# A change to a kernel

A Trainium2 kernel in Tile. Each change is traced through the code before it is run; then its result is given, and at the end why.

## The kernel

This version passes the check below. Parts that the changes do not touch are left out, as marked.

~~~python
from contextlib import ExitStack
import concourse.bass as bass
import concourse.tile as tile
from concourse import mybir
F32 = mybir.dt.float32
F32R = mybir.dt.float32r
BF16 = mybir.dt.bfloat16
I32 = mybir.dt.int32
AF = mybir.ActivationFunctionType
OP = mybir.AluOpType
AX = mybir.AxisListType
ET = mybir.EngineType
ds = bass.ds
PSUM = bass.MemoryType.PSUM
DRAM = bass.MemoryType.DRAM
P = 128
S = 14
D = 256
H = 4
F = 64
ZW = H * (F + 1)
# ... lines 22 to 27 left out
NEG = -1000.0
BIG = 1e30
# ... lines 30 to 40 stand in the diff
    return bass.AP(tensor=ap.tensor, offset=ap.offset + offset, ap=dims)
def group_starts(nsub):
    return list(range(0, nsub, S)) + [nsub]
def gnn(ctx, tc, io, N, E):
    nc = tc.nc
    NSUB = -(-E // P)
    gs = group_starts(NSUB)
    G = len(gs) - 1
    KT = max(1, sum(t >= NSUB - 24 for t in gs[1:-1]))
    GU = NSUB // S
    GB = min(XB_FROM, G)
    NB = -(-N // P)
    NW = (NB + 1) * P
    SP_ = S * P
    def groups(g):
        return range(gs[g], gs[g + 1])
    def rows(t):
        return min(P, E - t * P)
    const = ctx.enter_context(tc.tile_pool(name="const", bufs=1))
    dram = ctx.enter_context(tc.tile_pool(name="dram", bufs=1, space=DRAM))
# ... lines 61 to 65 left out
    dl_tab = dram.tile([NSUB, P], BF16, name="dl_tab")
    nc.scalar.preload_act_table_set("natural_log_exp_and_others")
    src_sb = const.tile([P, NSUB], I32, name="src_sb")
    n0 = gs[1]
# ... lines 70 to 77 stand in the diff
    nc.scalar.dma_start(gf_i, io["gfl"].partition_broadcast(P))
    consts = const.tile([P, 2 * P + 1], F32, name="consts")
    nc.scalar.dma_start(consts, io["consts"])
# ... lines 81 to 96 stand in the diff
    nc.vector.memset(ones3, 1.0)
    gf = const.tile([P, 2 * G], F32, name="gf")
    nc.vector.tensor_copy(gf, gf_i)
    first, last = gf[:, :G], gf[:, G:]
    dloc = const.tile([P, NSUB], F32, name="dloc")
    pen_f = const.tile([P, NSUB + 1], F32, name="pen_f")
    RG = 10
    parts = [(0, 1)] + [(a, min(a + RG, GU)) for a in range(1, GU, RG)]
    parts = [(gs[a], gs[b], first[:, a:b]) for a, b in parts if b <= GU]
    parts += [(gs[g], gs[g + 1], first[:, g:g + 1]) for g in range(GU, G)]
    vio = const.tile([P, 2 * len(parts) + 8], F32, name="vio")
# ... lines 108 to 114 left out
        c0, c1, firsts = parts[r]
# ... lines 116 to 120 left out
    def order(r, pool):
        c0, c1, _ = parts[r]
# ... lines 123 to 187 left out
    def tables(psum, wk):
        nc.vector.memset(negs, -BIG)
        nc.vector.tensor_scalar(gout, gf_i[:1, :G], float(N - P), None, op0=OP.min)
        nc.vector.tensor_copy(oidx, fpart[:, G - KT:])
        v0 = 2 * len(parts)
        dg = wk.tile([P, G], F32, tag="hw", name="dg")
        if G > 1:
            nc.vector.tensor_sub(dg[:, :G - 1], first[:, 1:], first[:, :G - 1])
            nc.vector.tensor_scalar(dg[:, :G - 1], dg[:, :G - 1], float(P), None, op0=OP.is_gt)
            nc.vector.tensor_reduce(vio[:, v0:v0 + 1], dg[:, :G - 1], axis=AX.X, op=OP.max)
        if G > KT:
            nc.vector.tensor_scalar(vio[:, v0 + 1:v0 + 2], first[:, G - KT - 1:G - KT], float(N - P), None,
                                    op0=OP.is_gt)
        nc.vector.tensor_scalar(vio[:, v0 + 2:v0 + 3], first[:, G - 1:], float(N - P), None, op0=OP.is_lt)
        nc.vector.tensor_scalar(dg[:, :G], nbs, float(P), None, op0=OP.is_gt)
        nc.vector.tensor_reduce(vio[:, v0 + 3:v0 + 4], dg[:, :G], axis=AX.X, op=OP.max)
        vsum = wk.tile([P, 1], F32, tag="vsum", name="vsum")
        nc.vector.tensor_reduce(vsum, vio, axis=AX.X, op=OP.add)
        nc.sync.dma_start(wc[:, :, :D], io["W_h"].rearrange("(k p) f -> p k f", p=P))
        att = wk.tile([P, 2, D], F32, tag="tt", name="att", bufs=1)
        nc.sync.dma_start(att, io["att"].partition_broadcast(P).rearrange("p (a f) -> p a f", a=2))
        yield
        yield
        ws = wk.tile([P, D], F32, tag="ag", name="ws")
        for k in range(2):
            for a in range(2):
                nc.vector.tensor_mul(ws, wc[:, k, :D], att[:, a, :])
                nc.vector.tensor_reduce(wc[:, k, D + a * H:D + (a + 1) * H],
                                        ws.rearrange("p (h f) -> p h f", h=H), axis=AX.X, op=OP.add)
        yield
        ones_m = wk.tile([P, P], F32, tag="mk", name="ones_m")
        nc.vector.memset(ones_m, 1.0 / D)
        nc.vector.memset(wc[:, :, WX - 1:], 1.0 / D)
        pm = psum.tile([P, WX - 1], F32, tag="pt", name="pm")
        for k in range(2):
            nc.tensor.matmul(pm, ones_m, wc[:, k, :WX - 1], start=(k == 0), stop=(k == 1))
        yield
        for k in range(2):
            nc.vector.tensor_sub(wc[:, k, :WX - 1], wc[:, k, :WX - 1], pm)
        pv = psum.tile([1, 1], F32, tag="pt", name="pv")
        nc.tensor.matmul(pv, vsum, ones_m[:, :1], start=True, stop=True)
        yield
        tf = wk.tile([1, 1], F32, tag="vsum", name="tf")
        nc.vector.tensor_scalar(tf, pv, 0.0, None, op0=OP.is_gt)
        nc.vector.tensor_copy(trips, tf)
    def break_columns():
        h = NSUB // 2
        for c0, c1 in ((1, h), (h, NSUB)):
            nc.vector.tensor_tensor(pen_f[:, c0:c1], dloc[:, c0:c1], dloc[:, c0 - 1:c1 - 1], op=OP.not_equal)
            nc.vector.tensor_scalar(pen_f[:, c0:c1], pen_f[:, c0:c1], -BIG, None, op0=OP.mult)
            yield
        nc.vector.memset(pen_f[:, :GU * S].rearrange("p (g s) -> p g s", s=S)[:, :, 0], -BIG)
        for g in range(GU, G):
            nc.vector.memset(pen_f[:, gs[g]:gs[g] + 1], -BIG)
        nc.vector.memset(pen_f[:, NSUB:], -BIG)
    def break_rows(psum, wk):
        gi = wk.tile([P, 2], I32, tag="gi", name="gi", bufs=1)
        nc.vector.memset(gi, -(1 << 20))
        nc.sync.dma_start(gi[:G, :1], io["gfl"][:G].unsqueeze(1))
        if G > 1:
            nc.sync.dma_start(gi[1:G, 1:], io["gfl"][G:2 * G - 1].unsqueeze(1))
        fl = wk.tile([P, 2, G], F32, tag="fl", name="fl", bufs=1)
        whole = dloc[:, :GU * S].rearrange("p (g s) -> p g s", s=S)
        for c, e in ((0, 0), (1, S - 1)):
            nc.vector.tensor_copy(fl[:, c, :GU], whole[:, :, e])
            for g in range(GU, G):
                t = gs[g] if c == 0 else gs[g + 1] - 1
                nc.vector.tensor_copy(fl[:, c, g:g + 1], dloc[:, t:t + 1])
        pr = psum.tile([P, 2, P], F32, tag="pt", name="pr")
        for c in range(2):
            nc.tensor.transpose(pr[:G, c, :], fl[:, c, :], ident)
        yield
        gf2 = wk.tile([P, 2], F32, tag="gf2", name="gf2", bufs=1)
        nc.vector.tensor_copy(gf2, gi)
        fx = wk.tile([P, P + 1], F32, tag="fx", name="fx", bufs=1)
        lx = wk.tile([P, P + 1], F32, tag="lx", name="lx", bufs=1)
        nc.vector.memset(fx[:G, P:], BIG)
        nc.vector.tensor_copy(fx[:G, :P], pr[:G, 0])
        nc.vector.tensor_sub(lx[:G, :1], gf2[:G, 1:], gf2[:G, :1])
        nc.vector.tensor_copy(lx[:G, 1:], pr[:G, 1])
        yield
        pen = wk.tile([P, 3, P + 1], F32, tag="pen", name="pen", bufs=1)
        nc.vector.memset(pen[:G], 0.0)
        nc.vector.tensor_tensor(pen[:G, 0], fx[:G], lx[:G], op=OP.not_equal)
        nc.vector.tensor_tensor(pen[:G, 1, :P], lx[:G, 1:], lx[:G, :P], op=OP.not_equal)
        nc.vector.tensor_tensor(pen[:G, 2, :P], fx[:G, 1:], fx[:G, :P], op=OP.not_equal)
        nc.vector.tensor_scalar(pen[:G], pen[:G], -BIG, None, op0=OP.mult)
        nc.sync.dma_start(pen_tab, pen[:G].rearrange("g a p -> g (a p)"))
    def place_rows(t0, psum, wk):
        w = min(P, NSUB - t0)
# ... lines 278 to 283 stand in the diff
    def rsqrt_steps(out, var, tmp):
        nc.scalar.activation(out, var, AF.Ln, bias=eps_c)
        nc.scalar.activation(out, out, AF.Exp, scale=-0.5)
        yield
        nc.vector.tensor_mul(tmp, out, out)
        yield
        nc.vector.scalar_tensor_tensor(tmp, var, LN_EPS, tmp, op0=OP.add, op1=OP.mult)
        yield
        nc.vector.tensor_scalar(tmp, tmp, -0.5, 1.5, op0=OP.mult, op1=OP.add)
        yield
        nc.vector.tensor_mul(out, out, tmp)
    def weave(*steps):
        todo = list(steps)
        while todo:
# ... lines 298 to 312 left out
        for _ in finish_steps(o, ag, h, rstd, pool):
            pass
    def finish_steps(o, ag, h, rstd, pool):
# ... lines 316 to 321 left out
        nc.vector.tensor_tensor(t.rearrange("p (h f) -> p h f", f=F), ag[:, :, :F],
                                rd.unsqueeze(2).to_broadcast([P, H, F]), op=OP.mult)
        yield
        nc.vector.scalar_tensor_tensor(t, h, rstd, t, op0=OP.mult, op1=OP.add)
# ... lines 326 to 331 left out
        next(steps)
        yield
        weave(steps)
        nc.vector.scalar_tensor_tensor(rs[:, 1:], mv[:, :1], -1.0, rs[:, :1], op0=OP.mult, op1=OP.mult)
        nc.scalar.activation(o, t, AF.Identity, bias=rs[:, 1:], scale=rs[:, :1])
# ... lines 337 to 343 stand in the diff
    cs = list(zip(cuts, cuts[1:]))
    stat = stage.enter_context(tc.tile_pool(name="stat", bufs=1))
    def mlp(hw, h2_dst, pool, pps, parts_=(None,)):
        w = len(parts_) * P
        p1 = pps.tile([P, 2, w], F32, tag="pt", name="p1")
        r1 = pool.tile([P, 2, w], F32, tag="r1", name="r1", bufs=1)
        for m in range(2):
# ... lines 351 to 369 stand in the diff
            if part is not None:
                part(p2[:, :, cols_])
    def part_stats(g, pool):
        def part(p2):
            mk = pool.tile([P, P], F32, tag="mk", name="mk")
            nc.vector.tensor_scalar(mk, iota_r, nbs[:, g:g + 1], None, op0=OP.is_lt)
# ... lines 376 to 386 left out
        xg = gp.tile([P, 2, D], F32, tag="xg", name="xg")
# ... lines 388 to 391 left out
        pt = pe.tile([P, 2, D], F32, tag="pe", name="pt")
# ... lines 393 to 406 left out
        nc.vector.tensor_tensor(d, m_, m.unsqueeze(2).to_broadcast([P, 2, w]), op=OP.subtract)
        nc.vector.tensor_mul(d, d, d)
        nc.vector.tensor_tensor(d, d, n_.unsqueeze(1).to_broadcast([P, 2, w]), op=OP.mult)
        nc.vector.tensor_add(d, d, q_)
        nc.vector.tensor_reduce(v, d, axis=AX.X, op=OP.add)
    def stats_early(pool, wk):
# ... lines 413 to 416 left out
        if SG > 0:
            rn = pool.tile([P, 1], F32, name="st_rn")
            nc.vector.tensor_reduce(en[:, :1], nbs[:, :SG], axis=AX.X, op=OP.add)
# ... lines 420 to 425 left out
    def stats_of_groups(mv, mp):
# ... lines 427 to 429 left out
        merge(mean, var, ST["es"], ST["em"], ST["eq"], ST["en"], 1.0 / N, ST["dif"])
        nc.vector.tensor_scalar(var, var, 1.0 / N, 0.0, op0=OP.mult, op1=OP.max)
# ... lines 432 to 460 stand in the diff
                nc.vector.tensor_add(hw[:, :, 0], hw[:, :, 0], old)
            if g + 1 < G:
                end = nc.values_load(span_i[:1, g:g + 1], engines=[ET.DVE], min_val=0, max_val=P - 1,
                                     skip_runtime_bounds_check_because="the value is clamped")
                new = wk.tile([P, 2], F32, tag="carry", name="carry")
                nc.vector.tensor_scalar(new, pT[:, :, ds(end, 1)].rearrange("p k o -> p (k o)"), keep0[:, g:g + 1],
                                        None, op0=OP.mult)
# ... lines 468 to 474 stand in the diff
            if g < two and g % 2 == 0:
                HW[g + 1] = wk.tile([P, 2, 2 * P], F32, tag="hw", name="hw")
                yield from totals(g, acc, xw, HW[g + 1][:, :, :P])
                return
            hw = HW.pop(g, None)
            if hw is None:
                hw = wk.tile([P, 2, P], F32, tag="hw", name="hw1")
                yield from totals(g, acc, xw, hw)
                both = [g]
# ... lines 484 to 492 stand in the diff
            xw = wk.tile([P, D], F32, tag="xw", name="xw", bufs=3)
            nc.sync.dma_start(xw, io["x"][ds(base, P)])
            return xw
        def first_table():
            b_bc = be_bc.unsqueeze(1).to_broadcast([P, TB, D])
            whole = N // (TB * P) * TB * P
            todo = [(r0, r0 + TB * P, P, TB) for r0 in range(0, whole, TB * P)]
            for r0 in range(whole, N, P):
                todo.append((r0, min(r0 + P, N), min(P, N - r0), 1))
            loaded = []
            wide = pen_f.shape[1] >= TB * D
            for i in range(len(todo) + LEAD):
                if i < len(todo):
                    a0, a1, n, b = todo[i]
                    if wide and i % (LEAD + 1) == 0:
                        xr = pen_f[:, :TB * D].rearrange("p (b d) -> p b d", b=TB)
                    else:
                        xr = gp.tile([P, TB, D], F32, tag="xr", name="xr", bufs=LEAD + (not wide))
                    xr = xr[:n, :b]
                    nc.sync.dma_start(xr, io["x"][a0:a1].rearrange("(p b) d -> p b d", p=n))
                    loaded.append(xr)
                if i >= LEAD:
                    a0, a1, n, b = todo[i - LEAD]
                    xr = loaded.pop(0)
# ... lines 517 to 526 stand in the diff
            for t in range(t0, t1):
# ... lines 528 to 554 stand in the diff
        PT, XG, HL = {}, {}, {}
        def fetch(k):
            g, j0, w = pairs_[k]
            XG[k] = gp.tile([P, 2, D], F32, tag="xg", name="xg")
            for i in range(w):
                t = gs[g] + j0 + i
                nc.gpsimd.indirect_dma_start(
                    out=XG[k][:, i, :], out_offset=None, in_=io["x"] if g < GB else xb_tab,
                    in_offset=bass.IndirectOffsetOnAxis(ap=src_sb[:, t:t + 1], axis=0))
        def features(k):
            g, j0, w = pairs_[k]
            pt = PT[k] = pe.tile([P, 2, D], F32, tag="pe", name="pt")
            if g < GB:
                nc.tensor.matmul(pt[:, :w], ones3, bias3[:, :w], start=True, stop=False)
            for i in range(w):
                nc.tensor.matmul(pt[:, i, :], EA.pop(gs[g] + j0 + i), we_sb, start=not g < GB, stop=(not g < GB or i == w - 1))
# ... lines 571 to 581 left out
        def add_up(k):
            g, j0, w = pairs_[k]
            n = gs[g + 1] - gs[g]
            if j0 == 0:
                ACC[g] = pg.tile([P, 2, D], F32, tag="acc", name="acc")
            hl = HL.pop(k)
            for i in range(w):
                nc.tensor.matmul(ACC[g].rearrange("p a d -> p (a d)"), OH[g][:, j0 + i],
                                 hl[:, i].rearrange("p a d -> p (a d)"), start=(j0 + i == 0), stop=(j0 + i == n - 1))
        K = len(pairs_)
        firsts_ = [k for k in range(K) if pairs_[k][1] == 0]
        lasts_ = [k for k in range(K) if k + 1 == K or pairs_[k + 1][1] == 0]
        TG = max(0, min(G - 3, GB + len(parts) + 2))
        with tc.manual_schedule(engines={ET.DVE, ET.PE, ET.Activation, ET.SP}):
            def run(gen):
                for _ in gen:
# ... lines 598 to 629 stand in the diff
                    if g == GB - 1:
# ... lines 631 to 639 stand in the diff
                    if 1 <= k:
# ... lines 641 to 669 stand in the diff
                    step(rest)
                if g >= GB:
                    step(checks)
                if k < K and g == TG and pairs_[k][1] == 0:
                    while step(side):
# ... lines 675 to 694 stand in the diff
        nc.sync.dma_start(io["h2T"].rearrange("(k p) n -> p k n", p=P), h2T)
    def middle(h2T, stats, ahead=()):
        with ExitStack() as st:
            mp = st.enter_context(tc.tile_pool(name="mp", bufs=1))
            BB = CH // P
            yp = st.enter_context(tc.tile_pool(name="yp", bufs=2))
            zp = st.enter_context(tc.tile_pool(name="zp", bufs=1))
            sm = st.enter_context(tc.tile_pool(name="sm", bufs=3))
            pz = st.enter_context(tc.tile_pool(name="pz", bufs=4, space=PSUM))
# ... lines 704 to 725 left out
            def relus(ci, k):
# ... lines 727 to 729 left out
                nc.scalar.activation(M["hn", ci][:, k, :c1 - c0], h2T[:, k, c0:c1], AF.Relu,
                                     bias=sh[:, k:k + 1], scale=sc[:, k:k + 1])
# ... lines 732 to 749 left out
            def products(ci):
# ... lines 751 to 753 left out
                for b in range((c1 - c0) // P):
                    if b % 2 == 0:
                        qs.append(pz.tile([P, 2, 4 * P], F32, tag="pz", name="q"))
# ... lines 757 to 762 left out
            def tables_out(ci):
# ... lines 764 to 781 left out
                for q, j, n in two:
# ... lines 783 to 786 left out
                    for b in range(n):
                        nc.scalar.activation(zt[:, j + b, :ZW].rearrange("p (h f) -> p h f", f=F + 1)[:, :, :F],
                                             q[:, b, :D].rearrange("p (h f) -> p h f", f=F), AF.Copy,
                                             scale=rr[:, j + b:j + b + 1])
                for z0, z1 in ((c0, min(c1, N // P * P)), (max(c0, N // P * P), min(c1, N))):
                    if z1 > z0:
                        b0, n = (z0 - c0) // P, min(P, z1 - z0)
# ... lines 794 to 805 left out
            with tc.manual_schedule(engines={ET.DVE, ET.PE, ET.Activation, ET.SP}):
# ... lines 807 to 819 left out
                for i in range(nch + 3):
# ... lines 821 to 834 left out
                    if i in late and todo:
                        load(todo.pop(0))
# ... lines 837 to 840 left out
    stage.close()
    with ExitStack() as st:
        one = st.enter_context(tc.tile_pool(name="one2", bufs=1))
        ring = one.tile([P, RING * S, ZR], F32, name="ring")
        ohp = st.enter_context(tc.tile_pool(name="ohp2", bufs=2))
# ... lines 846 to 856 stand in the diff
        for i in range(3):
            d_ = one.tile([H, P + 1], F32, name=f"down{i}")
# ... lines 859 to 861 left out
            downs.append(d_)
            ups.append(u_)
        T = {"slot": 0}
        def size(g):
            return gs[g + 1] - gs[g]
# ... lines 867 to 880 left out
        def loads(g):
# ... lines 882 to 888 left out
            T["dlb", g], T["edw", g] = dlb, edw
        def load_pen(g):
# ... lines 891 to 893 left out
            T["pen", g] = pen
        def load_h(g):
            base = nc.values_load(gf_i[:1, g:g + 1], engines=[ET.SP], min_val=0, max_val=N - 1,
                                  skip_runtime_bounds_check_because=IN_RANGE)
            hw = wk.tile([P, 2, P], F32, tag="hw", name="hw2")
            nc.sync.dma_start(hw, hT_tab.rearrange("(k p) n -> p k n", p=P)[:, :, ds(base, P)])
# ... lines 900 to 910 stand in the diff
            nc.scalar.copy(by_head(brk, g), pen_f[:, gs[g]:gs[g + 1]].unsqueeze(1).to_broadcast([P, H, n]))
            nc.scalar.copy(brk[:, H * n:H * n + 1], negs)
# ... lines 913 to 919 stand in the diff
                    yield
                nc.tensor.matmul(pd[:, j].rearrange("p h c -> p (h c)"), ohT[:, j * P:(j + 1) * P],
# ... lines 922 to 934 stand in the diff
            nc.vector.tensor_tensor_scan(out[:, :n], T["brk", g][:, :n], v[:, :n], -BIG, op0=OP.add, op1=OP.max)
        def scan_back(out, v, g):
            n = H * size(g)
            nc.vector.tensor_tensor_scan(out[:, :n][:, ::-1], T["brk", g][:, 1:n + 1][:, ::-1], v[:, :n][:, ::-1],
                                         -BIG, op0=OP.add, op1=OP.max)
        def logits(g):
            n = H * size(g)
            e = wk.tile([P, S * H], F32, tag="e", name="e")
            v = wk.tile([P, S * H], F32, tag="v", name="v")
            nc.vector.tensor_reduce(by_edge(e, g), T.pop(("pd", g))[:, :size(g)], axis=AX.X, op=OP.add)
            nc.vector.tensor_add(by_edge(e, g), by_edge(e, g), T["zg", g][:, :, ZW:])
            nc.vector.scalar_tensor_tensor(e[:, :n], e[:, :n], SLOPE, e[:, :n], op0=OP.mult, op1=OP.max)
            nc.vector.tensor_scalar(v[:, :n], e[:, :n], 0.0, NEG, op0=OP.is_equal, op1=OP.mult)
            nc.vector.tensor_add(v[:, :n], v[:, :n], e[:, :n])
            run = wk.tile([P, S * H], F32, tag="run", name="run")
# ... lines 950 to 956 stand in the diff
        def rows_between(g):
            pen, tr = T.pop(("pen", g)), T.pop(("tr", g))
            down, up = downs[g % 3], ups[g % 3]
            nc.vector.tensor_tensor_scan(down[:, 1:], pen[:, 1, :P], tr[:, 0], down[:, :1], op0=OP.add, op1=OP.max)
            nc.vector.tensor_tensor_scan(up[:, :P][:, ::-1], pen[:, 2, :P][:, ::-1], tr[:, 1][:, ::-1], -BIG,
                                         op0=OP.add, op1=OP.max)
            both = wk.tile([H, 2, P], F32, tag="both", name="both")
            nc.vector.tensor_add(both[:, 0], down[:, :P], pen[:, 0, :P])
# ... lines 965 to 972 stand in the diff
        def maxima(g):
            n, w = H * size(g), size(g)
            top, bk, v = T.pop(("top", g)), T.pop(("bk", g)), T.pop(("v", g))
            ends = by_head(top, g)[:, :, 0:w:w - 1]
            nc.vector.tensor_tensor(ends, ends, bk.rearrange("p c h -> p h c"), op=OP.max)
            run = wk.tile([P, S * H], F32, tag="run2", name="run2")
            scan_on(run, top, g)
# ... lines 980 to 986 stand in the diff
                dm = wk.tile([1, H], F32, tag="dm", name="dm")
                nc.vector.tensor_tensor(dm, bk[:1, 0], by_head(m, g)[:1, :, 0], op=OP.subtract)
                nc.scalar.activation(dm, dm, AF.Exp)
                T["dm", g] = dm
            T.pop(("brk", g))
        def weigh(g, j0, w):
            n = size(g)
            if j0 == 0:
                T["acc", g] = pa.tile([P, H, F + 1], F32, tag="acc", name="acc2")
            y = yp.tile([P, 2, H, F + 1], F32, tag="y", name="y")
            nc.vector.tensor_tensor(
                y[:, :w], T["zg", g][:, j0:j0 + w, :ZW].rearrange("p s (h f) -> p s h f", f=F + 1),
                by_edge(T["ex", g], g)[:, j0:j0 + w].unsqueeze(3).to_broadcast([P, w, H, F + 1]), op=OP.mult)
            for i in range(w):
                nc.tensor.matmul(T["acc", g].rearrange("p h f -> p (h f)"), T["oh", g][:, j0 + i, :],
                                 y[:, i].rearrange("p h f -> p (h f)"), start=(j0 + i == 0), stop=(j0 + i == n - 1))
        def carry(g):
            acc = T["acc", g]
# ... lines 1005 to 1021 left out
            yield from finish_steps(o, T.pop(("acc", g)), px, T.pop(("edw", g))[:, EW - 1:], wk)
# ... lines 1023 to 1038 left out
        def run(gen):
            for _ in gen:
                pass
        def step(queue):
            while queue:
                if next(queue[0], True) is None:
                    return
                queue.pop(0)
        with tc.manual_schedule(engines={ET.DVE, ET.PE, ET.Activation, ET.SP}):
# ... lines 1048 to 1057 left out
            for i in range(G + 2):
                work = summed(i)
                units = [(g, *u) for g in work for u in pairs(g)]
                hots = [onehots(g) for g in summed(i + 1)]
                outs = [leave(g) for g in summed(i - 1) if ("acc", g) in T]
# ... lines 1063 to 1077 left out
                def some(k, parts=True):
                    for _ in range(min(k, len(units))):
                        weigh(*units.pop(0))
                        if parts:
                            next(parts_, None)
                if i == G - 1 and i > turn + 1:
                    for j in range(len(units)):
                        some(1)
                        if j % 2:
                            step(outs)
                        else:
                            step(hots)
                    while outs or hots:
                        step(outs)
                        step(hots)
                    logits(i)
                    out = [leave(g) for g in work]
                    step(out)
                    step(out)
                    rows_between(i)
                    step(out)
                    continue
# ... lines 1100 to 1106 stand in the diff
                for g in among([i - 1] if i <= turn else []):
                    rows_between(g)
                if i < G:
                    logits(i)
# ... lines 1111 to 1132 stand in the diff
            lo_f = one.tile([P, 1], F32, name="lo_f")
            lo_i = one.tile([P, 1], I32, name="lo_i")
            b_f = one.tile([P, 1], F32, name="b_f")
            nc.vector.memset(b_f, 0.0)
            with tc.For_i(0, NB, 1):
                nc.vector.tensor_scalar(lo_f, b_f, float(N - P), None, op0=OP.min)
                nc.vector.tensor_copy(lo_i, lo_f)
                nc.vector.tensor_scalar(b_f, b_f, float(P), None, op0=OP.add)
                base = nc.values_load(lo_i[:1], engines=[ET.SP, ET.Activation], min_val=0, max_val=N - P,
                                      skip_runtime_bounds_check_because="the value is a minimum with the bound")
                body(lo_f, base)
    def edge_columns(t, lo_f, pool):
# ... lines 1145 to 1148 left out
        dl = pool.tile([P, 1], F32, tag="s_dl", name="s_dl")
        nc.vector.tensor_copy(dl, dc_)
        nc.vector.tensor_sub(dl, dl, lo_f)
        oh = pool.tile([P, P], F32, tag="s_oh", name="s_oh")
        nc.vector.tensor_scalar(oh, iota_r, dl, None, op0=OP.is_equal)
        return sc_, oh
    def slow_first(h2T, lo_f, base):
        with ExitStack() as st:
            pool = st.enter_context(tc.tile_pool(name="sl0", bufs=1))
            pps = st.enter_context(tc.tile_pool(name="sl0p", bufs=1, space=PSUM))
            tot = pool.tile([P, D], F32, name="tot")
            nc.vector.memset(tot, 0.0)
            with tc.For_i(0, NSUB, 1) as t:
                sc_, oh = edge_columns(t, lo_f, pool)
# ... lines 1163 to 1166 left out
                acc = pps.tile([P, D], F32, name="s_acc")
# ... lines 1168 to 1171 left out
            pT = pps.tile([P, 2, P], F32, tag="pt", name="s_pT")
# ... lines 1173 to 1178 left out
    def slow_second(lo_f, base):
        with ExitStack() as st:
            pool = st.enter_context(tc.tile_pool(name="sl1", bufs=1))
            pps = st.enter_context(tc.tile_pool(name="sl1p", bufs=1, space=PSUM))
# ... lines 1183 to 1196 left out
            def logits(t):
                sc_, oh = edge_columns(t, lo_f, pool)
# ... lines 1199 to 1203 left out
                ohT = pool.tile([P, P], BF16, tag="s_ohT", name="s_ohT")
                nc.vector.tensor_scalar(ohT, dbc, fp, None, op0=OP.is_equal)
                pd = pps.tile([P, H, 3], F32, tag="s_pd", name="s_pd")
# ... lines 1207 to 1215 left out
            with tc.For_i(0, NSUB, 1) as t:
                zg, oh, ohT, v = logits(t)
# ... lines 1218 to 1261 left out
    with tc.For_i(0, redo, 1):
        with tc.tile_pool(name="tab_s", bufs=1) as ts_:
# ... lines 1264 to 1270 left out
def kernel(**inputs):
# ... lines 1272 to 1275 left out
    x, src, dst, ea = a["x"], a["src"], a["dst"], a["edge_attr_128"]
    N, E = x.shape[0], src.shape[0]
    NSUB = -(-E // P)
    starts = group_starts(NSUB)
    EP = NSUB * P
# ... lines 1281 to 1291 left out
    eap = np.zeros((EP, P), ea.dtype)
# ... lines 1293 to 1318 left out
    io = {k[3:]: nc.dram_tensor(k, v.shape, mybir.dt.from_np(v.dtype), kind="ExternalInput").ap()
          for k, v in arrays.items()}
    io["out"] = nc.dram_tensor("out", (N, D), F32, kind="ExternalOutput").ap()
    for k, s in kernel.debug.items():
        io[k] = nc.dram_tensor("out_" + k, s, F32, kind="ExternalOutput").ap()
# ... lines 1324 to 1327 left out
kernel.debug = {}
~~~

## The check

Each version is built for the chip and then run in the instruction-level simulator with its race detector on. The run must end, and the outputs must be finite and agree with the reference within bounds. A version can fail by a data race, a semaphore race, a deadlock, NaN or inf, wrong values, a read of memory that it has not written, or a refusal by the build. The simulator fills memory that was never written with NaN and refuses most reads of bytes that still belong to an earlier tile. Tile gives a tile its slot at its first write; tiles of one tag take their slots in the order in which the code first writes them, while other ready work may be reordered; a deadlock over slots is found when the kernel is built.

## Change 1, to the kernel above

~~~diff
--- before.py
+++ after.py
@@ -30,17 +30,19 @@
 XB_FROM = 8
 TB = 4
 LEAD = 2
+LOOK = 3
 RING = 5
 YB = 8
-SHORT = 9
+SHORT = 7
 XTB = 4
-FIRST = 256
+FIRST = 384
 CH = 512
 IN_RANGE = "the value is an id of a node, which the kinds of inputs bound"
 def dram_view(ap, offset, dims):
     return bass.AP(tensor=ap.tensor, offset=ap.offset + offset, ap=dims)
 def group_starts(nsub):
     return list(range(0, nsub, S)) + [nsub]
+DBG=[0]
 def gnn(ctx, tc, io, N, E):
     nc = tc.nc
     NSUB = -(-E // P)
@@ -70,8 +72,6 @@
     nc.sync.dma_start(src_sb[:, :n0], io["src_p"][:, :n0])
     we_sb = const.tile([P, D], F32, name="we_sb")
     nc.scalar.dma_start(we_sb, io["W_edge"])
-    be_row = const.tile([1, D], F32, name="be_row")
-    nc.scalar.dma_start(be_row, io["b_edge"])
     be_bc = const.tile([P, D], F32, name="be_bc")
     nc.scalar.dma_start(be_bc, io["b_edge"].rearrange("o d -> (o d)").partition_broadcast(P))
     gf_i = const.tile([P, 2 * G], I32, name="gf_i")
@@ -81,16 +81,17 @@
     ident = consts[:, :P]
     iota_r = consts[:, P:2 * P]
     iota_c = consts[:, 2 * P:2 * P + 1]
-    be3 = const.tile([1, 3, D], BF16, name="be3")
-    br = const.tile([1, D], F32, name="br")
-    nc.vector.tensor_copy(be3[:, 0], be_row)
-    nc.vector.tensor_sub(br, be_row, be3[:, 0])
-    nc.vector.tensor_copy(be3[:, 1], br)
-    nc.vector.tensor_sub(be3[:, 2], br, be3[:, 1])
     bias3 = const.tile([3, 2, D], BF16, name="bias3")
-    for c in range(3):
-        for i in range(2):
-            nc.scalar.dma_start(bias3[c:c + 1, i], be3[:, c])
+    def bias_rows(row):
+        be3 = row[:1, :3 * D // 2].bitcast(BF16).rearrange("p (c d) -> p c d", c=3)
+        br = row[:1, 2 * D:3 * D]
+        nc.vector.tensor_copy(be3[:, 0], be_bc[:1])
+        nc.vector.tensor_sub(br, be_bc[:1], be3[:, 0])
+        nc.vector.tensor_copy(be3[:, 1], br)
+        nc.vector.tensor_sub(be3[:, 2], br, be3[:, 1])
+        for c in range(3):
+            for i in range(2):
+                nc.scalar.dma_start(bias3[c:c + 1, i], be3[:, c])
     nil = const.tile([P, 1, 1], F32, name="nil")
     nc.vector.memset(nil, 0.0)
     ones3 = const.tile([3, P], BF16, name="ones3")
@@ -278,6 +279,7 @@
         pr = psum.tile([P, P], F32, tag="pt", name="pr2")
         nc.tensor.transpose(pr[:w], dloc[:, t0:t0 + w], ident)
         yield
+        yield
         pb = wk.tile([P, P], BF16, tag="pb", name="pb")
         nc.scalar.copy(pb[:w], pr[:w])
         nc.sync.dma_start(dl_tab[t0:t0 + w], pb[:w])
@@ -337,7 +339,7 @@
     stage = ExitStack()
     tab = stage.enter_context(tc.tile_pool(name="tab", bufs=1))
     h2T = tab.tile([P, 2, NW], F32, name="h2T")
-    eap = stage.enter_context(tc.tile_pool(name="eap", bufs=2))
+    eap = stage.enter_context(tc.tile_pool(name="eap", bufs=3))
     cuts = [0] + [min(c0, NB * P) for c0 in range(FIRST, NB * P + CH, CH)]
     if cuts[-1] - cuts[-2] > P:
         cuts.insert(-1, cuts[-1] - P)
@@ -346,25 +348,27 @@
     def mlp(hw, h2_dst, pool, pps, parts_=(None,)):
         w = len(parts_) * P
         p1 = pps.tile([P, 2, w], F32, tag="pt", name="p1")
+        print('DBGp1',DBG[0],p1.name if hasattr(p1,'name') else p1)
         r1 = pool.tile([P, 2, w], F32, tag="r1", name="r1", bufs=1)
         for m in range(2):
             for k in range(2):
                 nc.tensor.matmul(p1[:, m, :], w1_sb[:, k, m * P:(m + 1) * P], hw[:, k, :w],
                                  start=(k == 0), stop=(k == 1))
-            yield
+            yield 1 if m == 0 else 4
         for m in range(2):
             nc.scalar.activation(r1[:, m, :], p1[:, m, :], AF.Relu, bias=b1_c[:, m:m + 1])
-        yield
         p2 = pps.tile([P, 2, w], F32, tag="pt", name="p2")
+        print('DBGp2',DBG[0])
         for m in range(2):
             for k in range(2):
                 nc.tensor.matmul(p2[:, m, :], w2_sb[:, k, m * P:(m + 1) * P], r1[:, k, :],
                                  start=(k == 0), stop=(k == 1))
-            yield
+            yield 1 if m == 0 else 4
         for i, part in enumerate(parts_):
             if i:
-                yield
+                yield 1
             cols_ = slice(i * P, (i + 1) * P)
+            print('DBGpart',DBG[0],i)
             for m in range(2):
                 nc.scalar.activation(h2_dst(m, i), p2[:, m, cols_], AF.Identity, bias=b2_c[:, m:m + 1])
             if part is not None:
@@ -432,29 +436,23 @@
         nc.vector.tensor_add(mean, mean, b2_c)
     AHEAD = []
     with ExitStack() as st:
-        gp = st.enter_context(tc.tile_pool(name="gp", bufs=14))
+        gp = st.enter_context(tc.tile_pool(name="gp", bufs=11))
         ldp = st.enter_context(tc.tile_pool(name="ldp", bufs=1))
         wk = st.enter_context(tc.tile_pool(name="wk", bufs=2))
-        hlp = st.enter_context(tc.tile_pool(name="hlp", bufs=4))
-        ohp = st.enter_context(tc.tile_pool(name="ohp", bufs=2))
-        pi = st.enter_context(tc.tile_pool(name="pi", bufs=1, space=PSUM))
-        pe = st.enter_context(tc.tile_pool(name="pe", bufs=4, space=PSUM))
+        hlp = st.enter_context(tc.tile_pool(name="hlp", bufs=6))
+        ohp = st.enter_context(tc.tile_pool(name="ohp", bufs=3))
+        pe = st.enter_context(tc.tile_pool(name="pe", bufs=5, space=PSUM))
         pg = st.enter_context(tc.tile_pool(name="pg", bufs=2, space=PSUM))
         pps = st.enter_context(tc.tile_pool(name="pps", bufs=1, space=PSUM))
-        carried, turned = [None], set()
-        row0 = pi.tile([P, 3 * P], F32, name="row0")
-        iota_p = row0[:, :P]
-        nc.vector.tensor_copy(iota_p, iota_r)
+        carried = [None]
         def totals(g, acc, xw, hw):
             ag = wk.tile([P, D], F32, tag="ag", name="ag")
             nc.vector.scalar_tensor_tensor(ag, xw, opem[:, g:g + 1], acc[:, 1], op0=OP.mult, op1=OP.add)
             nc.vector.tensor_add(ag, ag, acc[:, 0])
-            yield
-            pT = row0[:, P:].rearrange("p (k n) -> p k n", k=2)
+            pT = acc[:, 0].rearrange("p (k n) -> p k n", k=2)
             for k in range(2):
                 nc.tensor.transpose(pT[:, k, :], ag[:, k * P:(k + 1) * P], ident)
-            yield
-            turned.add(g)
+            yield 3
             nc.scalar.copy(hw, pT)
             old = carried[0]
             if old is not None:
@@ -468,7 +466,6 @@
                 if old is not None:
                     nc.vector.scalar_tensor_tensor(new, old, whole0[:, g:g + 1], new, op0=OP.mult, op1=OP.add)
                 carried[0] = new
-            yield
         HW = {}
         def flush(g, acc, xw):
             two = G - G % 2 - 2
@@ -484,9 +481,12 @@
             else:
                 yield from totals(g, acc, xw, hw[:, :, P:])
                 both = [g - 1, g]
+            yield -1
             bases = [nc.values_load(gf_i[:1, q:q + 1], engines=[ET.Activation], min_val=0, max_val=N - 1,
                                     skip_runtime_bounds_check_because=IN_RANGE) for q in both]
             yield from mlp(hw, lambda m, i: h2T[:, m, ds(bases[i], P)], wk, pps, [part_stats(q, wk) for q in both])
+            if len(both) > 1:
+                room[0] = 3
         def window(g):
             base = nc.values_load(gf_i[:1, g:g + 1], engines=[ET.SP], min_val=0,
                                   max_val=N - 1, skip_runtime_bounds_check_because=IN_RANGE)
@@ -517,10 +517,10 @@
                     nc.vector.tensor_tensor(xr, xr, b_bc[:n, :b], op=OP.add)
                     nc.sync.dma_start(xb_tab[a0:a1].rearrange("(p b) d -> p b d", p=n), xr)
                 yield
-        def pieces(m):
-            t0, t1 = gs[2 * m], gs[min(2 * m + 2, G)]
-            ea_t = eap.tile([P, 2 * SP_], F32, tag="ea", name="ea_t")
-            cuts = [0, 2, 8, t1 - t0] if m == 0 else [0, t1 - t0]
+        def pieces(g):
+            t0, t1 = gs[g], gs[g + 1]
+            ea_t = eap.tile([P, SP_], F32, tag="ea", name="ea_t")
+            cuts = [0, 2, 8, t1 - t0] if g == 0 else [0, t1 - t0]
             for c0, c1 in zip(cuts, cuts[1:]):
                 if c1 > c0:
                     nc.sync.dma_start(ea_t[:, c0 * P:c1 * P], io["eaT"][:, (t0 + c0) * P:(t0 + c1) * P])
@@ -528,27 +528,32 @@
                 EA[t] = ea_t[:, (t - t0) * P:(t - t0 + 1) * P]
         def ahead():
             c0 = AHEAD[-1][1] if AHEAD else 0
-            c1 = max([c for c in cuts if c0 <= c <= c0 + SP_], default=c0)
+            c1 = max([c for c in cuts if c0 <= c <= c0 + SP_ // 2], default=c0)
             if c1 > c0:
-                xa = eap.tile([P, 2 * SP_], F32, tag="ea", name="ea_x")
+                xa = eap.tile([P, SP_], F32, tag="ea", name="ea_x")
                 xa = xa[:, :2 * (c1 - c0)].rearrange("p (k n) -> p k n", k=2)
                 nc.sync.dma_start(xa, io["xT"].rearrange("(k p) n -> p k n", p=P)[:, :, c0:c1])
                 AHEAD.append((c0, c1, xa))
         def hot(g):
             n = gs[g + 1] - gs[g]
-            OH[g] = ohp.tile([P, S, P], F32R, tag="oh", name="oh")
+            oh = OH[g] = ohp.tile([P, S, P], F32R, tag="oh", name="oh")
+            if g == 0:
+                nc.vector.tensor_tensor(oh[:, :n], iota_r.unsqueeze(1).to_broadcast([P, n, P]),
+                                        dloc[:, gs[g]:gs[g] + n].unsqueeze(2).to_broadcast([P, n, P]), op=OP.is_equal)
+                return
+            for i in range(n):
+                nc.scalar.activation(oh[:, i], iota_r, AF.Square, bias=dloc[:, gs[g] + i:gs[g] + i + 1], scale=-1.0)
+                if i % 3 == 2:
+                    yield
             h = (n + 1) // 2
             for c0, c1 in ((0, h), (h, n)):
                 if c1 > c0:
-                    dl = dloc[:, gs[g] + c0:gs[g] + c1]
-                    nc.vector.tensor_tensor(OH[g][:, c0:c1], iota_p.unsqueeze(1).to_broadcast([P, c1 - c0, P]),
-                                            dl.unsqueeze(2).to_broadcast([P, c1 - c0, P]), op=OP.is_equal)
+                    nc.scalar.activation(oh[:, c0:c1], oh[:, c0:c1].bitcast(F32), AF.Relu, bias=1.0, scale=-2.0)
                 yield
         def zeros():
             for c0 in range(0, NW, 640):
                 nc.scalar.copy(h2T[:, :, c0:min(c0 + 640, NW)], nil.to_broadcast([P, 2, min(640, NW - c0)]))
-                if c0 % 1280:
-                    yield
+                yield
         pairs_ = [(g, j0, min(2, gs[g + 1] - gs[g] - j0)) for g in range(G) for j0 in range(0, gs[g + 1] - gs[g], 2)]
         EA, OH, ACC, XW = {}, {}, {}, {}
         early = stats_early(stat, wk)
@@ -598,32 +603,45 @@
                     pass
             run(positions(0, ldp))
             pieces(0)
+            bias_rows(gp.tile([P, TB * D], F32, tag="xr", name="row", bufs=LEAD))
             run(hot(0))
             load_rest()
             XW[0] = window(0)
+            if G > 1:
+                pieces(1)
             side = [positions(r, ldp) for r in range(1, len(parts))]
             rest = [first_table()]
             checks = [order(r, ldp) for r in range(len(parts))]
-            hots, flushes, final = iter(()), [], []
+            hots, active, extras, room = iter(()), [], [], [0]
             fill = zeros()
-            extras = [place_rows(t0, pps, wk) for t0 in range(0, NSUB, P)]
-            for f in (0, 1):
-                if f < K:
-                    fetch(f)
-                    features(f)
+            for f in range(min(LOOK, K)):
+                fetch(f)
+                features(f)
             def step(queue):
                 while queue:
                     if next(queue[0], True) is None:
                         return True
                     queue.pop(0)
                 return False
+            def drive(k, hurry):
+                for a in list(active):
+                    if k >= a[0] and (a[2] > 0 or active[0] is a):
+                        a[2] = next(a[1], 0)
+                        if a[2] == 0:
+                            active.remove(a)
+                        else:
+                            a[0] = k + (1 if hurry else abs(a[2]))
+                            if a[2] < 0:
+                                a[2] = -1
             for k in range(K + 2):
+                DBG[0]=k
                 g = pairs_[min(k, K - 1)][0]
+                hurry = g >= G - 2
                 if k < K and pairs_[k][1] == 0:
                     hots = hot(g + 1) if g + 1 < G else iter(())
-                    if g % 2 == 0 and g + 2 < G:
-                        pieces(g // 2 + 1)
-                    elif g % 2 == 0:
+                    if g + 2 < G:
+                        pieces(g + 2)
+                    else:
                         ahead()
                     if g + 1 < G:
                         XW[g + 1] = window(g + 1)
@@ -631,9 +649,9 @@
                         while step(rest):
                             pass
                 j = k - firsts_[g] if k < K else 99
-                if k + 2 < K:
-                    fetch(k + 2)
-                    features(k + 2)
+                if k + LOOK < K:
+                    fetch(k + LOOK)
+                    features(k + LOOK)
                 if k < K:
                     sums(k)
                     upper(k)
@@ -641,29 +659,27 @@
                         lower(k - 1)
                 elif k == K:
                     lower(k - 1)
-                fresh = k - 2 in lasts_
                 if k >= 2:
                     add_up(k - 2)
                     if k - 2 in lasts_:
-                        run(fill)
                         gg = pairs_[k - 2][0]
-                        flushes.append(flush(gg, ACC.pop(gg), XW.pop(gg)))
-                        if gg == G - 1:
-                            final.append(flushes[-1])
-                        if gg > TG and extras:
-                            flushes.append(extras.pop(0))
+                        active.append([k + (1 if hurry else 4), flush(gg, ACC.pop(gg), XW.pop(gg)), 1])
                 if k == min(2, K - 1):
                     places_rest()
-                if j >= 3:
+                if k == (31 if G > 8 else 1):
+                    run(fill)
+                elif 2 <= k < 31 and k % 3:
+                    next(fill, None)
+                if j >= 1:
                     next(hots, None)
                 if k < K and pairs_[min(k + 1, K - 1)][0] != g:
                     run(hots)
-                if k < 7:
-                    next(fill, None)
-                if k < K and not (fresh and len(flushes) == 1):
-                    step(flushes)
-                    if len(flushes) > 1 or g >= G - 2:
-                        step(flushes)
+                drive(k, hurry)
+                if room[0]:
+                    room[0] -= 1
+                    if extras and next(extras[0], True) is not None:
+                        extras.pop(0)
+                        room[0] = 0
                 if len(side) >= len(parts) - 1 or not rest:
                     step(side)
                 if 2 <= k < K and k % 2 == 0:
@@ -675,20 +691,16 @@
                         pass
                     while step(checks):
                         pass
-                    flushes.append(tables(pps, wk))
-                    extras = [break_columns(), break_rows(pps, wk)] + extras
+                    extras = [tables(pps, wk), break_columns(), break_rows(pps, wk)]
+                    extras += [place_rows(t0, pps, wk) for t0 in range(0, NSUB, P)]
                 if k == K - 1:
                     ahead()
                 if k == max(0, K - 6):
                     run(early)
-            if final and final[0] in flushes:
-                flushes.remove(final[0])
-                while G > 1 and G - 2 not in turned:
-                    step(flushes)
-                for _ in range(3):
-                    next(final[0], None)
-                flushes.append(final[0])
-            for q in (side, rest, checks, flushes, extras):
+            while active:
+                k += 1
+                drive(k, True)
+            for q in (side, rest, checks, extras):
                 while step(q):
                     pass
     if "h2T" in io:
@@ -846,11 +858,10 @@
         wk = st.enter_context(tc.tile_pool(name="wk2", bufs=3))
         yp = st.enter_context(tc.tile_pool(name="yp2", bufs=YB))
         ps = st.enter_context(tc.tile_pool(name="ps2", bufs=1, space=PSUM))
-        pa = st.enter_context(tc.tile_pool(name="pa2", bufs=3, space=PSUM))
-        cst = ps.tile([P, P + 2 * S * H + 4 * H], F32, name="cst")
-        pds = ps.tile([P, 3, S, H, 3], F32, name="pds")
-        iota_p = cst[:, :P]
-        nc.vector.tensor_copy(iota_p, iota_r)
+        pa = st.enter_context(tc.tile_pool(name="pa2", bufs=2, space=PSUM))
+        exs = ps.tile([P, 2, S * H], F32, name="exs")
+        pds = [ps.tile([P, S, H, 3], F32, name=f"pds{i}") for i in range(2)]
+        trbk = ps.tile([P, 2 * P + 4 * H], F32, name="trbk")
         niota = one.tile([P, 1], F32, name="niota")
         nc.vector.tensor_scalar(niota, iota_c, -1.0, None, op0=OP.mult)
         downs, ups = [], []
@@ -900,11 +911,11 @@
             T["hw", g] = hw
         def places(g):
             n = size(g)
-            ohT = ohp.tile([P, SP_], BF16, tag="ohT", name="ohT")
+            ohT = ohp.tile([P, SP_], BF16, tag="ohT", name="ohT", bufs=3)
             nc.scalar.activation(ohT[:, :n * P], T.pop(("dlb", g))[:, :n * P], AF.Square, bias=niota)
             T["ohT", g] = ohT
             yield
-            nc.scalar.activation(ohT[:, :n * P], ohT[:, :n * P], AF.Relu, bias=1.0, scale=-1.0)
+            nc.scalar.activation(ohT[:, :n * P], ohT[:, :n * P], AF.Relu, bias=1.0, scale=-2.0)
         def breaks(g):
             n = size(g)
             brk = wk.tile([P, S * H + 1], F32, tag="brk", name="brk", bufs=5)
@@ -913,7 +924,7 @@
             T["brk", g] = brk
         def dst_parts(g):
             n = size(g)
-            pd = T["pd", g] = pds[:, g % 3]
+            pd = T["pd", g] = pds[g % 2]
             ohT = T.pop(("ohT", g))
             for j in range(n):
                 if j and j % 2 == 0:
@@ -922,13 +933,15 @@
                                  T["edw", g].bitcast(BF16)[:, :3 * H], start=True, stop=True)
         def onehots(g):
             n = size(g)
-            T["oh", g] = ohp.tile([P, S, P], F32, tag="oh", name="oh", bufs=3)
+            oh = T["oh", g] = ohp.tile([P, S, P], F32, tag="oh", name="oh", bufs=3)
+            for i in range(n):
+                nc.scalar.activation(oh[:, i], iota_r, AF.Square, bias=dloc[:, gs[g] + i:gs[g] + i + 1], scale=-1.0)
+                if i % 4 == 3:
+                    yield
             h = (n + 1) // 2
             for c0, c1 in ((0, h), (h, n)):
                 if c1 > c0:
-                    nc.vector.tensor_tensor(
-                        T["oh", g][:, c0:c1], iota_p.unsqueeze(1).to_broadcast([P, c1 - c0, P]),
-                        dloc[:, gs[g] + c0:gs[g] + c1].unsqueeze(2).to_broadcast([P, c1 - c0, P]), op=OP.is_equal)
+                    nc.scalar.activation(oh[:, c0:c1], oh[:, c0:c1], AF.Relu, bias=1.0, scale=-2.0)
                 yield
         def scan_on(out, v, g):
             n = H * size(g)
@@ -950,7 +963,7 @@
             scan_on(run, v, g)
             top = wk.tile([P, S * H], F32, tag="top", name="top")
             scan_back(top, run, g)
-            tr = ps.tile([H, 2, P], F32, tag="tr", name="tr")
+            tr = trbk[:H, :2 * P].rearrange("h (c p) -> h c p", c=2)
             nc.tensor.transpose(tr[:, 0], by_head(top, g)[:, :, size(g) - 1], ident)
             nc.tensor.transpose(tr[:, 1], by_head(top, g)[:, :, 0], ident)
             T["v", g], T["top", g], T["tr", g] = v, top, tr
@@ -965,8 +978,8 @@
             nc.vector.tensor_add(both[:, 1], up[:, 1:], pen[:, 0, 1:])
             if g + 1 < G:
                 nc.scalar.copy(downs[(g + 1) % 3][:, :1], down[:, P:])
-            b0 = P + 2 * S * H + g % 2 * 2 * H
-            bk = cst[:, b0:b0 + 2 * H].rearrange("p (c h) -> p c h", c=2)
+            b0 = 2 * P + g % 2 * 2 * H
+            bk = trbk[:, b0:b0 + 2 * H].rearrange("p (c h) -> p c h", c=2)
             for c in range(2):
                 nc.tensor.transpose(bk[:, c], both[:, c], ident[:H, :H])
             T["bk", g] = bk
@@ -980,7 +993,7 @@
             m = wk.tile([P, S * H], F32, tag="m", name="m")
             scan_back(m, run, g)
             nc.vector.tensor_sub(v[:, :n], v[:, :n], m[:, :n])
-            ex = cst[:, P + (g % 2) * S * H:P + (g % 2 + 1) * S * H]
+            ex = exs[:, g % 2]
             nc.scalar.activation(ex[:, :n], v[:, :n], AF.Exp)
             T["ex", g] = ex
             if g > 0:
@@ -1100,7 +1113,6 @@
                 while out:
                     step(out)
                 step(outs)
-                step(hots)
                 some(1, False)
                 step(spots)
                 step(spots)
@@ -1111,22 +1123,24 @@
                 some(1)
                 step(hots)
                 some(1)
+                step(hots)
                 some(1)
                 step(outs)
+                step(hots)
                 for g in among([i] if i >= turn else []):
                     rows_between(g)
                 some(1)
+                step(hots)
                 step(outs)
                 some(1)
-                step(outs)
                 step(hots)
                 while outs:
                     step(outs)
-                some(len(units))
+                while units or hots:
+                    some(1)
+                    step(hots)
                 for _ in parts_:
                     pass
-                while hots:
-                    step(hots)
     def blocks(body):
         with ExitStack() as st:
             one = st.enter_context(tc.tile_pool(name="slow", bufs=1))
~~~

### Trace

1. Hunks in order.
 - Constants: `LOOK = 3`, `SHORT` 9 to 7, `FIRST` 256 to 384, and `DBG`.
 - Bias rows: `be_row`, `be3` and `br` leave `const`. `bias_rows` uses a `gp` tile of tag `xr`.
 - `place_rows`: one more yield between the write and the read of `pr`.
 - `eap`: 3 slots of one group each. `mlp` yields numbers and prints.
 - First stage pools: `gp` 11, `hlp` 6, `ohp` 3, `pe` 5, with `pi` gone. `pT` becomes `acc[:, 0]`.
 - `flush` sets `room`. `pieces`/`ahead` go per group, `hot` moves to ScalarE for groups from 1 on, and `zeros` yields every step.
 - Driver: `active`, `drive` and `room`. `tables` moves into `extras`.
 - Second stage: `exs`, two `pds`, `trbk`, `pa` 2, `ohT` bufs 3, one-hots on ScalarE, and moved `step(hots)` calls.

2. PSUM space. First stage: 5 + 2 + 1 = 8 banks, against 1 + 4 + 2 + 1 before. Each `pt`/`acc` tile is at most 2 × 256 × 4 = 2048 bytes, one bank. Second stage, printed part: `exs`, two `pds` and `trbk` are 4, with `pa` 2 making 6. Before: `cst`, `pds`, `tr` and `pa` 3 also made 6.

3. SBUF. First stage: `gp` drops 3 × 2048 and `eap` goes from 28672 to 21504. `const` drops 1024 + 1536 + 1024 = 3584. `ohp` gains 7168 and `hlp` gains about 8192. Net is slightly down. Second stage: `ohT` gains 3584, which the `const` saving cancels.

4. Bias rows. `row[:1, :384]` as BF16 is 768 elements, and `br` sits at columns 512 to 767, so they do not overlap. The DVE writes come before the ACT DMAs of `be3`, and those come before `features(0)`. Tag `xr` has bufs 2 here, and `LEAD + (not wide)` is also 2 when `wide` holds. The page text does not settle the narrow case.

5. One-hots. `Square` of `dloc - iota` gives 0 or at least 1 for integers. `Relu(1 - 2x)` then gives 1 or 0. The same holds for `ohT` in BF16, since rounding never brings a square of at least 1 below one half. ScalarE may write SBUF, so the operands are legal.

6. Is `pT` inside `acc` safe? The DVE reads of `acc[:, 1]` and `acc[:, 0]` precede the transposes, and that accumulation group is finished. The Trainium skill's PSUM page says `first_mm` clears bits, not data, and nothing accumulates further in that bank. A full group has 7 pairs. If the flush is appended at k, its first part runs at k+4 and its copy and carry at k+7. `ACC` two groups on is first written at k+8. With 2 slots of `pg` this fits.

7. Look-ahead. At trip k, `features(k + 3)` takes the fifth `pe` slot. The slot it reuses belonged to k-2, finished by `lower` at trip k-1. `EA` of group g-1 is fully used before `pieces(g + 2)`. `XW[g]` is read at first(g+1)+5, and the fourth window is written at first(g+1)+7. Both close. The zero fill ends at k = 31 at the latest, and the first h2T write of pair (0,1) is worked out next.

8. `mlp` timing. An odd group's flush is appended at k0 = 14m+1.
 - k0+4: `ag` and transposes. k0+7: copy, then `yield -1`.
 - k0+8 and k0+9: `p1` matmuls (yields 1 and 4).
 - k0+13 and k0+14: `p2`. k0+18 and k0+19: the parts, then `room[0] = 3`.
 For groups (0,1), k0 = 15 and the first h2T write is at 33, after 31, so the fill closes. The next pair's `p1` is at k0+22. Modulo 14, the `extras` steps fall at 6, 7 and 8, and the next `p1` write is at 9. The window is exactly three steps with no slack.

9. Do the `extras` keep their `pt` tile inside a window? `pps` has `bufs=1`, and `p1`, `p2`, `pm`, `pv` and `pr` share tag `pt`. `tables` takes six steps: step 4 writes `pm`, step 5 reads `pm` and writes `pv`, step 6 reads `pv`. Starting at residue 6, steps 1-3 and 4-6 fill two windows. `break_columns`, `break_rows` and `place_rows` are three steps each. All of that depends on starting at residue 6.

10. When are `extras` filled? They are filled under `g == TG and pairs_[k][1] == 0`, at k = 7·TG, after that trip's `room` block. With TG even, k is at residue 0 and the next window starts whole. With TG odd, k is at residue 7: the trips at 6 and 7 have already lowered `room[0]` to 1 with `extras` empty. The trip at residue 8 then runs step 1 of `tables` alone.

11. Continue odd TG. The next window runs steps 2, 3 and 4, so step 4, `nc.tensor.matmul(pm, ...)`, lands at residue 8. The reader `nc.vector.tensor_sub(wc..., pm)` is step 5, twelve trips later at residue 6. Between them, at residue 9, `mlp` first writes `p1` under the same tag with one slot. PE runs in written order under `manual_schedule`, so it stops there. The DVE reader of `pm` stands behind the DVE work of the trips between, which needs later PE results such as `features`. That is a cycle over a slot.

12. Is TG odd? `TG = min(G - 3, GB + len(parts) + 2)` with GB = 8 gives 10 + len(parts) for large G. The shape is not printed. With `wide` intended (NSUB at least 1023), GU runs from 73. For E = 160000, NSUB = 1250, GU = 89 and G = 90. The parts are 1 + 9 + 1 = 11, so TG = 21, odd. For GU of 74 to 81 with a partial group there are 10 parts and TG = 20, even. The outcome depends on size.

13. Small G. With TG near G-3, `hurry` shortens the yields. A pair's end can set `room` while the next `mlp` starts one trip later. `place_rows` holds `pr` across two yields, so the same kind of overlap is possible there too.

14. Second stage. `tr` in `trbk` is read by `rows_between(i-1)` before `logits(i)` rewrites it, as the printed order shows. `pds[g % 2]` depends on where `dst_parts` is driven, and those lines are left out. `pa` with two slots likely holds: `while outs` empties the `leave` of the groups in `summed(i - 1)` in trip i, before the acc of `summed(i + 1)` is written. In the main path, `while units or hots` finishes the one-hots before the next trip.

15. Weighing. Most changes close. The weak point is the single `pt` slot: `room` counts trips, not the phase of the generator, and an odd TG splits `tables` across an `mlp`. For a likely large shape this gives a build-time slot deadlock, met before any value is computed. An even TG would leave the version sound as far as the printed lines show. The forecast is a deadlock, with the unseen shape as the main doubt.

Verdict before the run: it deadlocks (chance of passing: 34 in 100).

### Result

The version deadlocked.

~~~text
DeadlockException: Deadlock detected!
Tile ea_t_4895 (needed by I-4896, InstDMACopy from kernel.py::526) is waiting for a slot of tag 'ea' of pool 'eap' (bufs=3); all of that tag's slots are held by ea_t_4357, ea_t_4536, ea_t_4717.
Tile p1_4809 (needed by I-4811, InstMatmult from kernel.py::355) is waiting for a slot of tag 'pt' of pool 'pps' (bufs=1); all of that tag's slots are held by pm_4780.
Tile xg_5087 (needed by I-5090, InstDMACopy from kernel.py::566) is waiting for a slot of tag 'xg' (without tag= or offset=, a tile's tag is its name) of pool 'gp' (bufs=11); all of that tag's slots are held by xg_4813, xg_4834, xg_4853, xg_4878, xg_4902, xg_4923, xg_4953, xg_4973, xg_4992, xg_5011, xg_5047.
If the tiles on a line above must be live at the same time, raise bufs= for their tag or give some of them another tag.
  line 1338, in kernel: with tile.TileContext(nc) as tc, ExitStack() as ctx:
~~~

## Trying a fix

Step 11 found this: `p1_4809` waits for the only `pt` slot, held by `pm_4780`; the full `ea` and `xg` tags follow. A window already running when `extras` is filled must be closed, and none opened under `hurry`, where `place_rows` could straddle `p1` likewise.

~~~diff
--- before.py
+++ after.py
@@ -486,5 +486,5 @@
                                     skip_runtime_bounds_check_because=IN_RANGE) for q in both]
             yield from mlp(hw, lambda m, i: h2T[:, m, ds(bases[i], P)], wk, pps, [part_stats(q, wk) for q in both])
-            if len(both) > 1:
+            if len(both) > 1 and not hurry:
                 room[0] = 3
         def window(g):
@@ -694,4 +694,5 @@
                     extras = [tables(pps, wk), break_columns(), break_rows(pps, wk)]
                     extras += [place_rows(t0, pps, wk) for t0 in range(0, NSUB, P)]
+                    room[0] = 0
                 if k == K - 1:
                     ahead()
~~~

Every window now starts whole: `tables` takes two windows of three trips, the other generators one each, so `pm`, `pv` and `pr` are read before the next `p1`. Extras left over run after `active` is empty, each to its end. No tile or slot is added. The main risk is a second fault in the second stage, such as the moved `pds` and `pa` reuse, whose driving lines are partly left out and which the build deadlock hid. Chance of passing: 70 in 100.

The patched version read memory that it had not written, or went out of bounds.

~~~text
RuntimeError: Attempt to read data for sbuf tensor dloc_84 (id: 15) accessed memory that's uninitialized
~~~

### A second try, on top of the first

The first fault is gone: the build now ends, and a fault that the deadlock hid shows. The message says that `dloc_84` is read before it is written, without naming the reader. Group 1 lies in part 1, whose `positions` is stepped once at the end of each trip. The kernel above took the first step of `hot(1)` at k = 3, after three such steps. The change turned `if j >= 3:` into `if j >= 1:`, so `hot(1)` reads three columns of `dloc` at k = 1, after one step; the left-out body likely writes them in the second or third. No wait orders a read before a later write. Group 0's trips must keep the old start. Later parts are stepped far ahead, or all at `TG`, so j = 1 can stay there.

~~~diff
--- before.py
+++ after.py
@@ -671,5 +671,5 @@
                 elif 2 <= k < 31 and k % 3:
                     next(fill, None)
-                if j >= 1:
+                if j >= (1 if g else 3):
                     next(hots, None)
                 if k < K and pairs_[min(k + 1, K - 1)][0] != g:
~~~

At k = 3, 4 and 5 `hot(1)` now reads columns 0-2, 3-5 and 6-8, each no earlier than in the passing kernel, and the trip k = 6 takes the rest, before `add_up` needs them at k = 9. The order on ScalarE shifts only in group 0, and `oh` has three slots. The remaining risk is a third fault in values or races, since the second stage had not visibly been reached by the simulator. Chance of passing: 77 in 100.

The patched version passed the check.

The run confirms both faults gone in the simulator, not on a chip. The patch cures them. It gives up the early start of `hot(1)`, and windows under `hurry`; `and not hurry` was never tested alone. Stepping `positions` sooner could be another mend. In the second try, "No wait orders a read before a later write" is false: Tile makes the later write wait; nothing makes the read wait for it. When `dloc` is written was guessed.

## Why change 1 failed

The first write of the next tile of a one-slot tag waits until the last use of the tile before it is done. PE and DVE follow written order under `manual_schedule`, so a reader written after that write frees the slot only if neither it nor the DVE work in front of it needs PE work written behind the waiting write. Here the DVE work in front of the reader of `pm` needs such PE work. This rests on the code and the message. The kernel above kept these generators in one `flushes` queue, where `step` finished each before the next.

The second fault has its own rule: in straight code, a read must be written after the write that it needs, since Tile takes dependencies from program order and by itself never delays a read for a write that comes later in it. `if j >= 3:` gave `positions` three steps before the first one-hots of group 1 read `dloc`. No slot was involved, and the build ended without objecting; the simulator's check for reads of unwritten memory showed it.

On a chip. The build stops while the instructions are being ordered, so no program exists and nothing reaches a chip.

The trace in hindsight. The forecast of a deadlock was right. Steps 8 to 11 decided it: the window 6, 7, 8, the leftover `room[0]` of 1, `pm` at 8, `p1` at 9 and the reader twelve trips on all recount correctly.

Step 12 rested on a guess, "For E = 160000", since the shape is not printed. For even `TG` the line `room[0] = 0` would be inert, so `TG` was likely odd; the first try added the `hurry` guard in the same run, so parity is not proven. Step 13's suspicion on small G was met by that guard, which no run tested alone. Steps 3 and 14 leaned on left-out lines for the `hl` size and the driving of `dst_parts`.

The trace did not ask whether `hot(1)`, now stepped from trip 1, reads columns of `dloc` before `positions(1, ldp)` has written them. The second run showed an unwritten read of `dloc`, and the patched version passed once that start was put back. So step 15's remark that an even `TG` would leave the version sound missed a fault that does not depend on parity.

To carry over. When generators sharing a one-slot tag move from one queue to a budget of trips, check where in the budget the list is filled. Step them from a partly spent budget and see whether a tile is left unread when the other user writes. When a consumer is stepped earlier, count its producer's steps before that trip as well.
